# A change to a kernel

A Trainium2 kernel in raw Bass. Each change is traced through the code before it is run; then its result is given, and at the end why.

## The inputs

The reference program's inputs, by name, type and shape:

~~~text
x: float32 [16, 64, 128]
ctx_1024: float32 [16, 64, 128]
mask_BxS2_ik0: int32 [16, 64]
L0_xattn_w_q: float32 [128, 128]
L0_xattn_w_kv: float32 [128, 256]
L0_xattn_w_proj: float32 [128, 128]
L0_xattn_b_proj: float32 [128]
L0_xattn_g_x: float32 [128]
L0_xattn_b_x: float32 [128]
L0_xattn_g_kv: float32 [128]
L0_xattn_b_kv: float32 [128]
L0_ffn_Wq: float32 [16, 128, 64]
L0_ffn_Wk: float32 [16, 128, 64]
L0_ffn_Wv: float32 [16, 8, 128, 64]
L0_ffn_Wo: float32 [16, 8, 64, 128]
L0_ffn_Wsel_v: float32 [16, 8, 128]
L0_ffn_Wsel_o: float32 [16, 8, 128]
L0_ffn_ln1_g: float32 [128]
L0_ffn_ln1_b: float32 [128]
L0_ffn_ln2_g: float32 [128]
L0_ffn_ln2_b: float32 [128]
L0_ffn_W1: float32 [128, 512]
L0_ffn_b1: float32 [512]
L0_ffn_W2: float32 [512, 128]
L0_ffn_b2: float32 [128]
~~~

## The kernel

This version passes the check below. Parts that the changes do not touch are left out, as marked.

~~~python
from contextlib import ExitStack
import numpy as np
import concourse.bass as bass
from concourse import mybir
F32 = mybir.dt.float32
F32R = mybir.dt.float32r
BF16 = mybir.dt.bfloat16
I32 = mybir.dt.int32
ALU = mybir.AluOpType
ACT = mybir.ActivationFunctionType
AX_X = mybir.AxisListType.X
P = 128
BATCH, SEQ, DIM = 16, 64, 128
TILES = BATCH * SEQ // P
XH, XD = 16, 8
H, HD, E = 16, 64, 8
HP = H // 2
NROT, HALF_ROT = 32, 16
# ... lines 19 to 24 stand in the diff
FILL = 1e9
BIG = 1e30
C_ID, C_BLK, C_COS, C_SIN, C_RANK, C_END = 0, 128, 132, 164, 196, 204
def constants():
    c = np.zeros((P, C_END), np.float32)
# ... lines 30 to 40 left out
    for pair in range(2):
        for e in range(E):
            for half in range(2):
                rows = (row // 32 == 2 * pair + half) & (row % 32 < 8 * SPLITS) & (row % 8 == e)
                sel[rows, pair, e, half * HD:(half + 1) * HD] = 1
# ... lines 46 to 51 left out
    assert not fill.any()
    return c, sel.reshape(P, 2 * E * P), np.stack(parts)
class Count:
    def __init__(self, sem, per, first=0):
# ... lines 56 to 61 stand in the diff
        self.att, self.rc, self.o, self.oT, self.X, self.X0, self.X1 = att, rc, o, oT, X, X0, X1
def build(nc, x, ctx_in, mask, w_q, w_kv, w_proj, b_proj, g_x, b_x, g_kv, b_kv, Wq, Wk, Wv, Wo,
          Wsel_v, Wsel_o, ln1_g, ln1_b, ln2_g, ln2_b, W1, b1, W2, b2, const, const_sel, const_fill, const_idb, out):
    st = ExitStack()
    with st:
        def sb(name, shape, dt=F32):
# ... lines 68 to 73 stand in the diff
        cos_t, sin_t = cst[:, C_COS:C_COS + NROT], cst[:, C_SIN:C_SIN + NROT]
        rank_t = cst[:, C_RANK:C_RANK + E]
        identb = sb("identb", [P, P], BF16)
        fill_row = sb("fill_row", [SPLITS, P], BF16)
        masked = sb("masked", [SPLITS, TILES, P], BF16)
        wq_sb = sb("wq_sb", [P, DIM])
        wkv_sb = sb("wkv_sb", [P, 2 * DIM])
        wproj_sb = sb("wproj_sb", [P, DIM])
# ... lines 82 to 85 left out
        COL = {n: cols[:, k:k + 1] for k, n in enumerate(
            ["g_x", "b_x", "g_kv", "b_kv", "ln1_g", "ln1_b", "b2"])}
        b1_sb = cols[:, 8:12]
        rows = sb("rows", [P, 3, DIM])
        powers = sb("powers", [P, 2 * TILES])
        eps_t = sb("eps_t", [P, 2 * TILES])
        x_all = sb("x_all", [P, TILES, DIM])
        c_all = sb("c_all", [P, TILES, DIM])
        src_all, x2_all = c_all, x_all
        keep_k = sb("keep_k", [P, TILES, P], BF16)
        oT_all = sb("oT_all", [P, HP, TILES * P])
# ... lines 97 to 107 left out
        x_p = sb("x_p", [P, XH, SEQ])
# ... lines 109 to 116 left out
        x2_s = sb("x2_s", [P, DIM])
        src_s = sb("src_s", [P, DIM])
# ... lines 119 to 133 left out
        go_r = sb("go_r", [P, H, E])
        q_bd = sb("q_bd", [P, HP, 2, 2, SEQ])
        f_mx = sb("f_mx", [P, H])
        att = sb("att", [P, H, P])
# ... lines 138 to 146 stand in the diff
            wv_hi = sb_1("wv_hi", [P, H, E * HD], F32R)
            wv_lo = sb_1("wv_lo", [P, H, E * HD], F32R)
            qk = sb_1("qk", [P, 2 * H, HD])
            kT = sb_1("kT", [P, HP, P])
            p_f = sb_1("p_f", [P, H, SEQ])
        with ExitStack() as arrival:
            big_w = arrival.enter_context(nc.sbuf_tensor("big_w", [P, H, E * HD], F32))
# ... lines 154 to 159 left out
        o_sb = x_p
        gy_flat = gy[:].rearrange("p k e n -> p (k e n)")
        mask_k = gy_flat[:, 0:TILES * P].bitcast(I32).rearrange("p (t s) -> p t s", t=TILES)
        wsel_raw = gy_flat[:, TILES * P:TILES * P + 2 * DIM].rearrange("p (a d) -> p a d", a=2)
        sel = x_att[:, 0:8, :].rearrange("p h s -> p (h s)").bitcast(BF16).rearrange("p (a m) -> p a m", m=P)
        W1_sb = x_att[:, 8:12, :].rearrange("p h s -> p (h s)")
        W2_sb = x_att[:, 12:16, :]
        ps = st.enter_context(nc.psum_tensor("ps", [P, 8, 512], F32))
        Y = [ps[:, 0, :], ps[:, 1, :]]
        A = ps[:, 2:4, :].rearrange("p a b -> p (a b)")
        T = ps[:, 4:6, :].rearrange("p a b -> p (a b)")
        X = ps[:, 6:8, :].rearrange("p a b -> p (a b)")
# ... lines 172 to 175 left out
        beside_room = Room(
# ... lines 177 to 182 left out
            X=T, X0=ps[:, 4, :], X1=ps[:, 5, :])
        def at_room(j):
            return beside_room if isinstance(j, int) and j == 1 else room
        loads = {n: sem("ld_" + n) for n in
# ... lines 187 to 209 left out
        f_y, f_vg, f_es = sem("f_y", H), sem("f_vg", H), sem("f_es", 3 * H // 2)
        STEPS = HP * E
        VEC_LOADS, FF_LOADS = 5, 11
        p_res, p_bc, p_gm, p_fin = sem("p_res"), sem("p_bc", STEPS), sem("p_gm", STEPS), sem("p_fin", STEPS)
# ... lines 214 to 219 stand in the diff
            return sum(on_dve(t) == dve for t in range(s + 1))
        p_lo = {dve: sem("p_lo_dve" if dve else "p_lo_pool", lows(STEPS - 1, dve)) for dve in (True, False)}
# ... lines 222 to 232 stand in the diff
        x_tok = x.rearrange("(t b) s d -> (b s) t d", b=2)
        ctx_tok = ctx_in.rearrange("(t b) s d -> (b s) t d", b=2)
        out_tok = out.rearrange("(t b) s d -> (b s) t d", b=2)
        wv_cols = Wv.rearrange("h e d p -> d h e p")
        wo_part = [w[:, :, :].rearrange("p (a b) n -> p a (b n)", b=2).rearrange("p a (e n) -> p a e n", e=E)
                   for w in (wo_hi, wo_lo)]
        wo_view = big_w[:, :, :].rearrange("p (a b) n -> p a (b n)", b=2).rearrange("p a (e n) -> p a e n", e=E)
        wv_view = wv_raw.rearrange("p h (e n) -> p h e n", e=E)
# ... lines 241 to 252 stand in the diff
            sp.dma_start(x_all[:], x_tok).then_inc(loads["x"].sem, 16)
            sp.dma_start(c_all[:], ctx_tok).then_inc(loads["ctx"].sem, 16)
            def column(name, a, load):
                sp.dma_start(COL[name], a.rearrange("(p o) -> p o", o=1)).then_inc(loads[load].sem, 16)
            def row(k, a, load):
                sp.dma_start(rows[:, k, :], a.rearrange("(o d) -> o d", o=1).broadcast_to([P, DIM])).then_inc(
                    loads[load].sem, 16)
            sp.dma_start(cst[:], const).then_inc(loads["const"].sem, 16)
            for name, a in [("g_x", g_x), ("b_x", b_x), ("g_kv", g_kv), ("b_kv", b_kv)]:
                column(name, a, "vec")
            for dst, a in [(wq_sb, w_q), (wkv_sb, w_kv), (wproj_sb, w_proj)]:
                sp.dma_start(dst[:], a).then_inc(loads["xw"].sem, 16)
            m_row = mask.rearrange("(o t b) s -> o t (b s)", o=1, b=2)
            sp.dma_start(mask_k, m_row.broadcast_to([P, TILES, P])).then_inc(loads["mask"].sem, 16)
            sp.dma_start(fill_row[:], const_fill).then_inc(loads["const"].sem, 16)
            row(0, b_proj, "vec")
            sp.dma_start(wsel_raw[:, 0, :], Wsel_v.rearrange("h e d -> (h e) d")).then_inc(loads["wsel"].sem, 16)
            sp.dma_start(wsel_raw[:, 1, :], Wsel_o.rearrange("h e d -> (h e) d")).then_inc(loads["wsel"].sem, 16)
            sp.dma_start(Wq_sb[:], Wq.rearrange("h d p -> d h p")).then_inc(loads["qk"].sem, 16)
            sp.dma_start(Wk_sb[:], Wk.rearrange("h d p -> d h p")).then_inc(loads["qk"].sem, 16)
            for k in range(4):
                for h in range(4 * k, 4 * k + 4):
                    sp.dma_start(wv_view[:, h], wv_cols[:, h]).then_inc(ld_wv[k].sem, 16)
            sp.dma_start(identb[:], const_idb).then_inc(loads["idb"].sem, 16)
            for name, a in [("ln1_g", ln1_g), ("ln1_b", ln1_b), ("b2", b2)]:
                column(name, a, "ff")
            for k in range(4):
                sp.dma_start(b1_sb[:, k:k + 1], b1[P * k:P * k + P].rearrange("(p o) -> p o", o=1)).then_inc(
                    loads["ff"].sem, 16)
            row(1, ln2_g, "ff")
            row(2, ln2_b, "ff")
            sp.wait_ge(xs_pv.sem, xs_pv.at(TILES - 1))
            sp.dma_start(sel, const_sel.rearrange("p (a m) -> p a m", m=P)).then_inc(loads["sel"].sem, 16)
            sp.dma_start(W1_sb, W1).then_inc(loads["ff"].sem, 16)
            sp.dma_start(W2_sb, W2.rearrange("(k p) n -> p k n", p=P)).then_inc(loads["ff"].sem, 16)
            for k in range(4):
                sp.wait_ge(f_y.sem, f_y.at(TILES - 1, 4 * k + 4))
                for hp in (2 * k, 2 * k + 1):
# ... lines 291 to 300 stand in the diff
                r = at_room(j)
                pe.wait_ge(xs_hat.sem, xs_hat.at(j))
                pe.transpose(r.X0[:, 0:P], r.hat[:, 0, :], ident)
                pe.transpose(r.X0[:, P:2 * P], r.hat[:, 1, :], ident).then_inc(xs_tp.sem, 1)
            def x_project(j):
# ... lines 306 to 308 left out
                pe.matmul(r.X0[:, 0:P], r.nT[:, 1, :], wkv_sb[:, DIM:], start=True, stop=True)
                pe.matmul(r.X0[:, 3 * P:4 * P], wkv_sb[:, 0:DIM], r.nT[:, 1, :],
                          start=True, stop=True).then_inc(xs_proj.sem, 1)
            def x_scores(j, half):
                r = at_room(j)
                def fill(c):
                    return pe.matmul(r.X[:, 512 * c:512 * c + 512], fill_row[:],
                                     masked[:, j, :].unsqueeze(1).broadcast_to([SPLITS, 4, P]), start=True,
                                     stop=False, skip_group_check=True)
                def four_heads(g):
                    for k in range(4):
                        pair, b = k // 2, k % 2
                        at = SEQ * (2 * (2 * g + pair) + b)
                        mm = pe.matmul(r.X[:, at:at + SEQ],
# ... lines 323 to 339 left out
            def x_ptrans(j):
                r = at_room(j)
                pe.wait_ge(xs_e.sem, xs_e.at(j))
                for k in range(8):
                    mm = pe.transpose(r.X[:, P * k:P * k + P], r.p[:, 2 * k:2 * k + 2, :].rearrange(
                        "p h s -> p (h s)"), ident)
                mm.then_inc(xs_pt.sem, 1)
            def x_values(j, half):
# ... lines 348 to 350 left out
                for h in range(XH // 2 * half, XH // 2 * (half + 1)):
                    mm = pe.matmul(r.X0[:, (XD + 1) * h:(XD + 1) * (h + 1)], r.att[:, h, :], r.v[:, h, :],
                                   start=True, stop=True)
                if half == 1:
                    mm.then_inc(xs_pv.sem, 1)
            def x_otrans(j):
                r = at_room(j)
                pe.wait_ge(xs_o.sem, xs_o.at(j))
                pe.transpose(r.X1[:, 0:P], r.o[:, :, :].rearrange("p h d -> p (h d)"), ident).then_inc(xs_ot.sem, 1)
# ... lines 360 to 369 left out
            def f_project(i):
# ... lines 371 to 376 left out
                for w, dst, done in ((Wq_sb, T, f_q), (Wk_sb, A, f_k)):
                    for c in range(2):
                        mm = pe.matmul(dst[:, 512 * c:512 * c + 512], srcT[:],
# ... lines 380 to 392 left out
            def f_turn(i, half, dst, done):
                pe.wait_ge(f_ra.sem, f_ra.at(i, 2 * half + 2))
                for k in range(8):
                    mm = pe.transpose(dst[:, P * k:P * k + P],
# ... lines 397 to 407 left out
            def f_scores(i, half):
# ... lines 409 to 411 left out
                for k in range(HP // 2 * half, HP // 2 * (half + 1)):
                    for b in range(2):
                        at = SEQ * (2 * k + b)
                        mm = pe.matmul(A[:, at:at + SEQ], q_bd[:, k, b].rearrange("p h s -> p (h s)"),
# ... lines 416 to 418 left out
            def f_ptrans(i):
                pe.wait_ge(f_e.sem, f_e.at(i))
                for k in range(8):
                    mm = pe.transpose(T[:, P * k:P * k + P], p_f[:, 2 * k:2 * k + 2, :].rearrange(
                        "p h s -> p (h s)"), ident)
                mm.then_inc(f_pt.sem, 1)
            def f_gtrans(i):
# ... lines 426 to 429 left out
                for q in range(QUADS):
                    mm = pe.transpose(x1[:, P * (q + 2):P * (q + 3)],
                                      go3[:, q].rearrange("p h s e -> p (h s e)"), identb[:])
                mm.then_inc(f_gt.sem, 1)
            def d_values(i, half):
# ... lines 435 to 439 left out
                for h in range(H // 2 * half, H // 2 * (half + 1)):
                    mm = pe.matmul(ps[:, 2 + h // 7, (HD + 1) * (h % 7):(HD + 1) * (h % 7 + 1)],
# ... lines 442 to 444 left out
            def d_otrans(i):
                pe.wait_ge(f_on.sem, f_on.at(i))
                for k in range(HP):
                    mm = pe.transpose(T[:, P * k:P * k + P],
# ... lines 449 to 464 left out
            pe.wait_ge(loads["const"].sem, 32)
            pe.wait_ge(loads["xw"].sem, 48)
# ... lines 467 to 475 left out
            pe.wait_ge(loads["wsel"].sem, 32)
            pe.transpose(Y[0][:, 0:P], wsel_raw[:, 0, :], ident)
            pe.transpose(Y[0][:, P:2 * P], wsel_raw[:, 1, :], ident).then_inc(set_t.sem, 1)
# ... lines 479 to 481 left out
            pe.wait_ge(loads["qk"].sem, 32)
            pe.wait_ge(wv_split.sem, 4)
            pe.wait_ge(wv_split_dve.sem, 4)
            pe.wait_ge(loads["idb"].sem, 16)
# ... lines 486 to 495 left out
            def experts(hf, beside):
                pe.wait_ge(p_res.sem, p_res.at(hf))
                for t in range(HT):
                    pe.matmul(acc[hf][:, P * t:P * t + P], z2_t[:, t, :], ident, start=(t == 0), stop=False,
                              skip_group_check=True)
                for s in range(AHEAD):
                    spread(hf, s)
                for s in range(STEPS):
                    if s + AHEAD < STEPS:
                        spread(hf, s + AHEAD)
                    if hf == 0 and s % (STEPS // WO_PIECES) == 0:
                        pe.wait_ge(wo_split.sem, s // (STEPS // WO_PIECES) + 1)
                    hi, lo = [w[:, s // E, s % E, :] for w in wo_part]
                    pe.wait_ge(p_hi.sem, p_hi.at(hf, s + 1))
                    pe.matmul(acc[hf], lo, g_hi[:, s % 4, :], start=False, stop=False, skip_group_check=True)
                    pe.matmul(acc[hf], hi, g_hi[:, s % 4, :], start=False, stop=False, skip_group_check=True)
                    wait_low(pe, hf, s)
                    pe.matmul(acc[hf], hi, g_lo[:, s % 4, :], start=False, stop=(s == STEPS - 1),
# ... lines 514 to 555 stand in the diff
                for b in range(2):
                    act.activation(dst[64 * b:64 * b + 64, :, 64 * b:64 * b + 64],
                                   src[64 * b:64 * b + 64, :].rearrange("p (h s) -> p h s", s=SEQ),
                                   ACT.Copy).then_inc(done.sem, 1)
            def x_norm(j):
                r = at_room(j)
                act.wait_ge(xs_tp.sem, xs_tp.at(j))
                act.activation(r.nT[:, 0, :], r.X0[:, 0:P], ACT.Identity, bias=COL["b_x"],
                               scale=COL["g_x"]).then_inc(xs_n.sem, 1)
                act.activation(r.nT[:, 1, :], r.X0[:, P:2 * P], ACT.Identity, bias=COL["b_kv"],
                               scale=COL["g_kv"]).then_inc(xs_n.sem, 1)
# ... lines 567 to 574 left out
            def x_ot_copy(j):
                r = at_room(j)
                act.wait_ge(xs_ot.sem, xs_ot.at(j))
                act.activation(r.oT[:], r.X1[:, 0:P], ACT.Copy).then_inc(xs_otc.sem, 1)
            def g_src(g):
# ... lines 580 to 582 left out
                act.activation(srcT_next[:], X1[:, 3 * P:4 * P], ACT.Copy).then_inc(g_srcT.sem, 1)
            def g_logit(g):
                act.wait_ge(g_g.sem, g_g.at(g))
                act.activation(lg_e[:].rearrange("p h e -> p (h e)"), X1[:, P:3 * P], ACT.Exp,
                               scale=-1.0).then_inc(g_lg.sem, 1)
            def f_take(i):
                if not first(i):
                    act.wait_ge(f_y.sem, f_y.at(i, 0))
                act.activation(srcT[:], srcT_next[:], ACT.Copy).then_inc(f_srcT.sem, 1)
                act.activation(srcT_hi[:], srcT_next[:], ACT.Copy).then_inc(f_srcT.sem, 1)
# ... lines 593 to 596 left out
                act.activation(gate[:], gate_next[:], ACT.Copy).then_inc(f_gate.sem, 1)
            def f_q_out(i):
                act.wait_ge(f_q.sem, f_q.at(i))
                act.activation(qk[:, 0:H, :].rearrange("p h s -> p (h s)"), T, ACT.Copy).then_inc(f_qkev.sem, 1)
            def f_k_out(i):
                act.wait_ge(f_k.sem, f_k.at(i))
                act.activation(qk[:, H:2 * H, :].rearrange("p h s -> p (h s)"), A, ACT.Copy).then_inc(f_qkev.sem, 1)
            def f_q_copy(i):
                act.wait_ge(f_qt.sem, f_qt.at(i))
                for a in range(2):
                    act.activation(q_bd[64 * a:64 * a + 64, :, :, a, :],
                                   A[64 * a:64 * a + 64, :].rearrange("p (k b s) -> p k b s", k=HP, b=2),
                                   ACT.Copy).then_inc(f_qb.sem, 1)
            def f_k_copy(i):
                act.wait_ge(f_kt.sem, f_kt.at(i))
                act.activation(kT[:].rearrange("p k s -> p (k s)"), T, ACT.Copy).then_inc(f_kb.sem, 1)
# ... lines 613 to 618 left out
            def f_gt_copy(i):
                act.wait_ge(f_gt.sem, f_gt.at(i))
                act.activation(goT_all[:, :, bass.ds(i * P, P)],
                               X1.bitcast(BF16)[:, 2 * P:(QUADS + 2) * P].rearrange("p (q t) -> p q t", q=QUADS),
                               ACT.Copy).then_inc(f_got.sem, 1)
            def d_ot_copy(i):
                act.wait_ge(f_ot.sem, f_ot.at(i))
                act.activation(oT_all[:, :, bass.ds(i * P, P)], T.rearrange("p (h t) -> p h t", h=HP),
                               ACT.Copy).then_inc(f_otev.sem, 1)
            def round_wo(k):
                act.wait_ge(ld_wo[k // 2].sem, 64)
                act.activation(wo_hi[:, 2 * k:2 * k + 2, :], big_w[:, 2 * k:2 * k + 2, :], ACT.Copy).then_inc(
# ... lines 631 to 643 left out
            act.wait_ge(loads["vec"].sem, 16 * VEC_LOADS)
            act.wait_ge(set_pool.sem, 1)
            def round_wv(lo, hi):
                for k in range(lo, hi):
                    act.wait_ge(ld_wv[k // 2].sem, 64)
                    act.activation(wv_hi[:, 2 * k:2 * k + 2, :], wv_raw[:, 2 * k:2 * k + 2, :],
                                   ACT.Copy).then_inc(wv_rounded.sem, 1)
# ... lines 651 to 661 left out
            act.activation(wsel_sb[:], Y[0][:, 0:2 * P], ACT.Copy).then_inc(ready_w.sem, 1)
# ... lines 663 to 665 left out
            with act.Fori(1, TILES - 2) as i:
                tile(i, i - 1, i + 1, i + 2)
            tile(TILES - 2, TILES - 3, TILES - 1, None)
            tile(TILES - 1, TILES - 2, None, None)
            round_wo(2)
            round_wo(3)
            def experts(hf, beside):
                for s in range(STEPS):
                    act.wait_ge(p_gm.sem, p_gm.at(hf, s + 1))
                    if s >= 4:
                        act.wait_ge(p_fin.sem, p_fin.at(hf, s - 3))
# ... lines 677 to 702 stand in the diff
                for j in range(lo, hi):
                    dve.bn_stats(x_bn[:, 0, j, :], x_all[:, j, :]).then_inc(xs_bn.sem, 1)
                    dve.bn_stats(x_bn[:, 1, j, :], c_all[:, j, :]).then_inc(xs_bn.sem, 1)
                dve.wait_ge(xs_bn.sem, 2 * hi)
                for j in range(lo, hi):
                    for k in range(2):
                        dve.bn_aggr(x_mv[:, k, j, :], x_bn[:, k, j, :]).then_inc(xs_mv.sem, 1)
            def x_center(j):
                r = at_room(j)
                dve.tensor_scalar(r.hat[:, 0, :], x_all[:, j, :], x_mv[:, 0, j, 0:1], x_r[:, 0, bass.ds(j, 1)],
                                  ALU.subtract, ALU.mult).then_inc(xs_hat.sem, 1)
                dve.tensor_scalar(r.hat[:, 1, :], c_all[:, j, :], x_mv[:, 1, j, 0:1], x_r[:, 1, bass.ds(j, 1)],
                                  ALU.subtract, ALU.mult).then_inc(xs_hat.sem, 1)
            def x_bias(j):
                if not first(j):
                    dve.wait_ge(fs_src.sem, fs_src.at(j, 0))
                dve.tensor_tensor(x2_s[:], x_all[:, j, :], rows[:, 0, :], ALU.add).then_inc(xs_b.sem, 1)
            def x_blocks(j):
# ... lines 721 to 723 left out
                dve.tensor_tensor(r.qd[:].rearrange("p b a h s -> p b (a h) s"), q.broadcast_to([P, 2, 4, SEQ]),
                                  head_block.rearrange("p (o h q) -> p o h q", o=1, q=1).broadcast_to([P, 2, 4, SEQ]),
                                  ALU.mult).then_inc(xs_qk.sem, 1)
                dve.tensor_tensor(r.kT[:], r.X0[:, 3 * P:4 * P], keep_k[:, j, :], ALU.mult).then_inc(xs_qk.sem, 1)
                dve.tensor_scalar(r.v[:, :, 0:XD], r.X0[:, 0:P].rearrange("p (h d) -> p h d", d=XD), 1.0, None,
                                  ALU.mult).then_inc(xs_qk.sem, 1)
            def x_soft(j):
# ... lines 731 to 735 left out
                dve.tensor_tensor(r.p[:], s, r.mx[:].unsqueeze(2).broadcast_to([P, XH, SEQ]),
                                  ALU.subtract).then_inc(xs_sub.sem, 1)
            def x_divide(j):
# ... lines 739 to 743 left out
                dve.tensor_tensor(r.o[:], o[:, :, 0:XD], r.rc[:].unsqueeze(2).broadcast_to([P, XH, XD]),
                                  ALU.mult).then_inc(xs_o.sem, 1)
            def x_end(j):
# ... lines 747 to 749 left out
                dve.tensor_tensor(x2_s[:], r.X1[:, P:2 * P], x2_s[:], ALU.add).then_inc(xs_x2.sem, 1)
                dve.wait_ge(xs_x2.sem, xs_x2.at(j))
                dve.bn_stats(f_bn[:], x2_s[:]).then_inc(fs_bn.sem, 1)
                dve.wait_ge(fs_bn.sem, fs_bn.at(j))
                dve.tensor_scalar(x2_all[:, j, :], x2_s[:], 1.0, None, ALU.mult)
                dve.bn_aggr(f_mv[:], f_bn[:]).then_inc(fs_mv.sem, 1)
# ... lines 756 to 871 left out
            dve.wait_ge(loads["x"].sem, 16)
            dve.wait_ge(loads["ctx"].sem, 16)
            x_stats(0, HEAD_TILES)
            dve.wait_ge(loads["mask"].sem, 16)
# ... lines 876 to 880 left out
            dve.wait_ge(loads["const"].sem, 32)
# ... lines 882 to 886 left out
            dve.wait_ge(loads["vec"].sem, 16 * VEC_LOADS)
# ... lines 888 to 890 left out
            for k in range(4):
                dve.wait_ge(wv_rounded.sem, k + 1)
                dve.tensor_tensor(wv_lo[:, 2 * k:2 * k + 2, :], wv_raw[:, 2 * k:2 * k + 2, :],
                                  wv_hi[:, 2 * k:2 * k + 2, :].bitcast(F32), ALU.subtract).then_inc(wv_split_dve.sem, 1)
# ... lines 895 to 900 left out
            for step in g_top2(0, None):
                step()
            dve.wait_ge(xs_r.sem, xs_r.at(1))
            tile(0, None, 1, 2)
            with dve.Fori(1, TILES - 2) as i:
                tile(i, i - 1, i + 1, i + 2)
            tile(TILES - 2, TILES - 3, TILES - 1, None)
            tile(TILES - 1, TILES - 2, None, None)
            def wo_low(k):
# ... lines 910 to 950 stand in the diff
                                  ALU.subtract).then_inc(p_lo[True].sem, 1)
            def experts(hf, beside):
                for s in range(STEPS + 2):
                    if s < STEPS:
                        dve.wait_ge(p_bc.sem, p_bc.at(hf, s + 1))
                        if s >= 4:
                            wait_low(dve, hf, s - 4)
                        dve.tensor_tensor(g_ring[s % 4], BC[s % 3], oT_all[:, s // E, hf * HTOK:(hf + 1) * HTOK],
                                          ALU.mult).then_inc(p_gm.sem, 1)
                    if s >= 2 and on_dve(s - 2):
                        low(hf, s - 2)
                    if s in beside:
                        beside[s]()
            for k in range(2):
                wo_low(k)
            dve.tensor_copy(z2_t, src_all[:, 0:HT, :]).then_inc(p_res.sem, 1)
            dve.wait_ge(f_es.sem, f_es.at(TILES - 1))
# ... lines 968 to 976 stand in the diff
                t = slice(lo, hi)
                var, ve, r = x_mv[:, :, t, 1], x_ve[:, :, t], x_r[:, :, t]
                width = hi - lo
                eps = eps_t[:, 0:2 * width].rearrange("p (a t) -> p a t", a=2)
                power = powers[:, 0:2 * width].rearrange("p (a t) -> p a t", a=2)
                pool.wait_ge(xs_mv.sem, 2 * hi)
                pool.tensor_tensor(ve, var, eps, ALU.add).then_inc(xs_r.sem, 1)
                for k, (dst, a, b, op) in enumerate((
                        (r, ve, power, ALU.pow), (ve[:, 0], var[:, 0], r[:, 0], ALU.mult),
                        (ve[:, 0], ve[:, 0], r[:, 0], ALU.mult), (ve[:, 0], ve[:, 0], eps[:, 0], ALU.add),
                        (ve[:, 0], ve[:, 0], power[:, 0], ALU.pow), (r[:, 0], ve[:, 0], r[:, 0], ALU.mult))):
                    pool.wait_ge(xs_r.sem, xs_r.at(n, k + 1))
                    pool.tensor_tensor(dst, a, b, op).then_inc(xs_r.sem, 1)
            def f_rstd(j):
                pool.wait_ge(fs_mv.sem, fs_mv.at(j))
                pool.tensor_tensor(f_ve[:, 0:1], f_mv[:, 1:2], eps_t[:, 0:1], ALU.add).then_inc(fs_r.sem, 1)
                pool.wait_ge(fs_r.sem, fs_r.at(j, 1))
                pool.tensor_tensor(f_ve[:, 1:2], f_ve[:, 0:1], powers[:, 0:1], ALU.pow).then_inc(fs_r.sem, 1)
            def g_gates(g):
                pool.wait_ge(g_top.sem, g_top.at(g))
                pool.tensor_tensor(oh1[:], oh1[:], oh2[:], ALU.add).then_inc(g_gate.sem, 1)
# ... lines 998 to 1000 left out
                pool.tensor_tensor(gate_next[:].rearrange("p a h e -> p (a h) e"), oh1[:], sg[:],
                                   ALU.mult).then_inc(g_gate.sem, 1)
            def f_rot_add(i, half):
                h, a = HALF_ROT, slice(H * half, H * half + H)
                pool.wait_ge(f_rot.sem, f_rot.at(i, 2 * half + 2))
                pool.tensor_tensor(qk[:, a, 0:h], rot_c[:, a, 0:h], rot_s[:, a, h:2 * h], ALU.add).then_inc(f_ra.sem, 1)
                pool.tensor_tensor(qk[:, a, h:2 * h], rot_c[:, a, h:2 * h], rot_s[:, a, 0:h],
                                   ALU.add).then_inc(f_ra.sem, 1)
            def f_expert_sum(i, pair):
                g = gy[:, 2 * (pair % 2):2 * (pair % 2) + 2]
                pool.wait_ge(f_vg.sem, f_vg.at(i, 2 * pair + 2))
                pool.tensor_tensor(g[:, :, 0:4, :], g[:, :, 0:4, :], g[:, :, 4:8, :], ALU.add).then_inc(f_es.sem, 1)
                pool.wait_ge(f_es.sem, f_es.at(i, 3 * pair + 1))
                pool.tensor_tensor(g[:, :, 0:2, :], g[:, :, 0:2, :], g[:, :, 2:4, :], ALU.add).then_inc(f_es.sem, 1)
                pool.wait_ge(f_es.sem, f_es.at(i, 3 * pair + 2))
                if pair == 0 and not first(i):
                    pool.wait_ge(f_pv.sem, f_pv.at(i, 0))
                pool.tensor_tensor(v[:, 2 * pair:2 * pair + 2, 0:HD], g[:, :, 0, :], g[:, :, 1, :],
                                   ALU.add).then_inc(f_es.sem, 1)
            def tile(i, d, g, x):
# ... lines 1021 to 1024 left out
                for pair in range(H // 2):
                    if pair == 6 and g is not None:
                        g_gates(g)
                    f_expert_sum(i, pair)
            pool.memset(powers[:], -0.5)
            pool.memset(eps_t[:], EPS)
# ... lines 1031 to 1038 left out
            x_rstd(1, HEAD_TILES, TILES)
            for k in range(4, 8):
                pool.wait_ge(wv_rounded.sem, k + 1)
                pool.tensor_tensor(wv_lo[:, 2 * k:2 * k + 2, :], wv_raw[:, 2 * k:2 * k + 2, :],
                                   wv_hi[:, 2 * k:2 * k + 2, :].bitcast(F32), ALU.subtract).then_inc(wv_split.sem, 1)
            f_rstd(0)
            g_gates(0)
            tile(0, None, 1, 2)
            with pool.Fori(1, TILES - 2) as i:
# ... lines 1048 to 1059 stand in the diff
                        pool.wait_ge(p_hi.sem, p_hi.at(hf, s + 1))
                        pool.tensor_tensor(g_lo[:, s % 4, :], g_ring[s % 4], g_hi[:, s % 4, :].bitcast(F32),
# ... lines 1062 to 1073 stand in the diff
        "L0_ffn_ln2_b", "L0_ffn_W1", "L0_ffn_b1", "L0_ffn_W2", "L0_ffn_b2"]
def kernel(**inputs):
    import concourse.bacc as bacc
    import ml_dtypes
# ... lines 1078 to 1089 left out
    args.append(nc.dram_tensor("out_0", (BATCH, SEQ, DIM), F32, kind="ExternalOutput").ap())
# ... lines 1091 to 1093 left out
~~~

## The check

Each version is built for the chip and then run in the instruction-level simulator with its race detector on. The run must end, and the outputs must be finite and agree with the reference within bounds. A version can fail by a data race, a semaphore race, a deadlock, NaN or inf, wrong values, a read of memory that it has not written, or a refusal by the build. The simulator fills memory that was never written with NaN and refuses most reads of bytes that still belong to an earlier tile.

## Change 1, to the kernel above

~~~diff
--- before.py
+++ after.py
@@ -19,6 +19,8 @@
 FF = 512
 HALVES, HTOK = 2, 512
 HT = HTOK // P
+QUARTERS, QTOK = 4, 256
+QT = QTOK // P
 QUADS = H // 4
 SPLITS = 3
 EPS = 1e-5
@@ -56,6 +58,14 @@
         self.sem, self.per, self.first = sem, per, first
     def at(self, i, k=None):
         return i * self.per + (self.per if k is None else k) + self.first
+class QuarterCount:
+    def __init__(self, shared, last, per):
+        self.shared, self.last, self.per = shared, last, per
+    def of(self, n):
+        return self.last if n == QUARTERS - 1 else self.shared
+    def at(self, n, k=None):
+        before = 0 if n == QUARTERS - 1 else n * self.per
+        return self.of(n), before + (self.per if k is None else k)
 class Room:
     def __init__(self, hat, nT, kT, v, qd, p, mx, att, rc, o, oT, X, X0, X1):
         self.hat, self.nT, self.kT, self.v, self.qd, self.p, self.mx = hat, nT, kT, v, qd, p, mx
@@ -68,6 +78,8 @@
             return st.enter_context(nc.sbuf_tensor(name, shape, dt))
         def sem(name, per=1, first=0):
             return Count(st.enter_context(nc.semaphore(name)), per, first)
+        def quarter_sem(name, per=1):
+            return QuarterCount(st.enter_context(nc.semaphore(name)), st.enter_context(nc.semaphore(name + "_last")), per)
         cst = sb("cst", [P, C_END])
         ident = cst[:, C_ID:C_ID + P]
         head_block = cst[:, C_BLK:C_BLK + 4]
@@ -138,9 +150,9 @@
         v = sb("v", [P, H, HD + 1])
         gy = sb("gy", [P, 4, E, HD])
         f_rc = sb("f_rc", [P, H])
-        tail_bn = sb("tail_bn", [P, 2, HT, 6])
-        tail_mv = sb("tail_mv", [P, 2, HT, 2])
-        tail_ve = sb("tail_ve", [P, 2, 2, HT])
+        tail_bn = sb("tail_bn", [P, 2, QUARTERS, QT, 6])
+        tail_mv = sb("tail_mv", [P, 2, QUARTERS, QT, 2])
+        tail_ve = sb("tail_ve", [P, 2, QUARTERS, 2, QT])
         with ExitStack() as phase_1:
             def sb_1(name, shape, dt=F32):
                 return phase_1.enter_context(nc.sbuf_tensor(name, shape, dt))
@@ -214,6 +226,8 @@
         wo_rounded, wo_split, p_hi = sem("wo_rounded"), sem("wo_split"), sem("p_hi", STEPS)
         WO_PIECES = H // 2
         AHEAD = 4
+        def beside_steps(at, tail):
+            return dict(zip([s + 31 * n for n in range(2) for s in at], tail(0) + tail(1)))
         def on_dve(s):
             return s % 3 == 0
         def lows(s, dve):
@@ -222,11 +236,11 @@
         def wait_low(engine, hf, s):
             done = p_lo[on_dve(s)]
             engine.wait_ge(done.sem, done.at(hf, lows(s, on_dve(s))))
-        t_acc, t_rt, t_bn, t_mv, t_r = sem("t_acc"), sem("t_rt"), sem("t_bn", HT), sem("t_mv", HT), sem("t_r", 2)
-        t_z, t_zt, t_y1, t_h, t_relu = sem("t_z", HT + 1), sem("t_zt"), sem("t_y1"), sem("t_h", 4), sem("t_relu", 4)
-        t_o, t_z2, t_z2t = sem("t_o"), sem("t_z2"), sem("t_z2t")
-        u_bn, u_mv, u_r, u_z = sem("u_bn", HT), sem("u_mv", HT), sem("u_r", 2), sem("u_z", HT + 1)
-        u_g, u_b, u_out, u_st = sem("u_g"), sem("u_b"), sem("u_out"), sem("u_st", 16)
+        t_acc, t_rt, t_bn, t_mv, t_r = quarter_sem("t_acc"), quarter_sem("t_rt"), quarter_sem("t_bn", QT), quarter_sem("t_mv", QT), quarter_sem("t_r", 2)
+        t_z, t_zt, t_y1, t_h, t_relu = quarter_sem("t_z", QT), quarter_sem("t_zt"), quarter_sem("t_y1"), quarter_sem("t_h", 4), quarter_sem("t_relu", 4)
+        t_o, t_z2, t_z2t = quarter_sem("t_o"), quarter_sem("t_z2"), quarter_sem("t_z2t")
+        u_bn, u_mv, u_r, u_x2 = quarter_sem("u_bn", QT), quarter_sem("u_mv", QT), quarter_sem("u_r", 2), sem("u_x2")
+        u_g, u_out, u_st = quarter_sem("u_g", QT), quarter_sem("u_out", QT), quarter_sem("u_st", 16)
         block = st.enter_context(nc.Block())
         def first(i):
             return isinstance(i, int) and i == 0
@@ -241,12 +255,15 @@
         g_ring = [gy[:, k, :, :].rearrange("p e n -> p (e n)") for k in range(4)]
         acc = [ps[:, 0, :], ps[:, 5, :]]
         BC = [ps[:, 1, :], ps[:, 6, :], ps[:, 7, :]]
-        TA = ps[:, 4, :]
-        TH = [ps[:, 2, :], ps[:, 3, :]]
+        def tail_banks(n):
+            a, h0, h1 = (1, 6, 7) if n == QUARTERS - 1 else (4, 2, 3)
+            return ps[:, a, 0:QTOK], [ps[:, h0, 0:QTOK], ps[:, h1, 0:QTOK]]
+        def columns(n):
+            return slice(n % 2 * QTOK, (n % 2 + 1) * QTOK)
         att_flat, bd_flat = att[:, :, :].rearrange("p h s -> p (h s)"), q_bd[:].rearrange("p a b c s -> p (a b c s)")
         r1T, y1T, z2T = att_flat[:, 0:HTOK], att_flat[:, HTOK:2 * HTOK], att_flat[:, 2 * HTOK:3 * HTOK]
         hT = bd_flat.rearrange("p (k t) -> p k t", k=4)
-        z_t = x_p[:, 0:8, :].rearrange("p h s -> p (h s)").rearrange("p (t d) -> p t d", t=HT)
+        z_t = x_p[:, 0:8, :].rearrange("p h s -> p (h s)")
         z2_t = x_qd[:].rearrange("p b a h s -> p (b a h s)").rearrange("p (t d) -> p t d", t=HT)
         @block.sync
         def _(sp):
@@ -291,10 +308,11 @@
                     for b in range(2):
                         sp.dma_start(wo_view[64 * b:64 * b + 64, hp],
                                      Wo[2 * hp + b].rearrange("e p n -> p e n")).then_inc(ld_wo[k].sem, 16)
-            with sp.Fori(0, HALVES) as hf:
-                sp.wait_ge(u_out.sem, u_out.at(hf))
-                sp.dma_start(out_tok[:, bass.ds(hf * HT, HT), :], x_all[:, bass.ds(hf * HT, HT), :]).then_inc(u_st.sem, 16)
-            sp.wait_ge(u_st.sem, u_st.at(HALVES - 1))
+            for n in range(QUARTERS):
+                sp.wait_ge(*u_out.at(n))
+                sp.dma_start(out_tok[:, n * QT:(n + 1) * QT, :], x_all[:, n * QT:(n + 1) * QT, :]).then_inc(u_st.of(n), 16)
+            sp.wait_ge(*u_st.at(QUARTERS - 2))
+            sp.wait_ge(*u_st.at(QUARTERS - 1))
         @block.tensor
         def _(pe):
             def x_transpose(j):
@@ -514,42 +532,46 @@
                               skip_group_check=True).then_inc(p_fin.sem, 1)
                     if s in beside:
                         beside[s]()
-            def turn_back(src, ready, hf, done):
-                pe.wait_ge(ready.sem, ready.at(hf))
-                for t in range(HT):
-                    mm = pe.transpose(TA[:, P * t:P * t + P], src(t), ident)
-                mm.then_inc(done.sem, 1)
-            def tail_rows(hf):
-                turn_back(lambda t: r1T[:, P * t:P * t + P], t_acc, hf, t_rt)
-            def tail_columns(hf):
-                turn_back(lambda t: z_t[:, t, :], t_z, hf, t_zt)
-            def tail_last(hf):
-                turn_back(lambda t: z2T[:, P * t:P * t + P], t_z2, hf, t_z2t)
-            def tail_hidden(hf, k):
+            def turn_back(src, ready, n, done):
+                pe.wait_ge(*ready.at(n))
+                for t in range(QT):
+                    mm = pe.transpose(tail_banks(n)[0][:, P * t:P * t + P], src[:, P * t:P * t + P], ident)
+                mm.then_inc(done.of(n), 1)
+            def tail_rows(n):
+                if n > 0:
+                    pe.wait_ge(*u_g.at(n - 1 if n < QUARTERS - 1 else n - 2))
+                turn_back(r1T[:, columns(n)], t_acc, n, t_rt)
+            def tail_columns(n):
+                turn_back(z_t[:, columns(n)], t_z, n, t_zt)
+            def tail_last(n):
+                turn_back(z2T[:, columns(n)], t_z2, n, t_z2t)
+            def tail_hidden(n, k):
                 if k == 0:
-                    pe.wait_ge(t_y1.sem, t_y1.at(hf))
+                    pe.wait_ge(*t_y1.at(n))
                 if k >= 2:
-                    pe.wait_ge(t_relu.sem, t_relu.at(hf, k - 1))
-                pe.matmul(TH[k % 2], W1_sb[:, P * k:P * k + P], y1T, start=True, stop=True).then_inc(t_h.sem, 1)
-            def tail_second(hf, k):
-                pe.wait_ge(t_relu.sem, t_relu.at(hf, k + 1))
-                mm = pe.matmul(TA, W2_sb[:, k, :], hT[:, k, :], start=(k == 0), stop=(k == 3))
+                    pe.wait_ge(*t_relu.at(n, k - 1))
+                pe.matmul(tail_banks(n)[1][k % 2], W1_sb[:, P * k:P * k + P], y1T[:, columns(n)], start=True,
+                          stop=True).then_inc(t_h.of(n), 1)
+            def tail_second(n, k):
+                pe.wait_ge(*t_relu.at(n, k + 1))
+                mm = pe.matmul(tail_banks(n)[0], W2_sb[:, k, :], hT[:, k, columns(n)], start=(k == 0), stop=(k == 3))
                 if k == 3:
-                    mm.then_inc(t_o.sem, 1)
-            def tail(hf):
-                return [lambda: tail_rows(hf), lambda: tail_columns(hf), lambda: tail_hidden(hf, 0),
-                        lambda: tail_hidden(hf, 1), lambda: tail_hidden(hf, 2), lambda: tail_hidden(hf, 3),
-                        lambda: tail_second(hf, 0), lambda: tail_second(hf, 1), lambda: tail_second(hf, 2),
-                        lambda: tail_second(hf, 3), lambda: tail_last(hf)]
+                    mm.then_inc(t_o.of(n), 1)
+            def tail(n):
+                return [lambda: tail_rows(n), lambda: tail_columns(n), lambda: tail_hidden(n, 0),
+                        lambda: tail_hidden(n, 1), lambda: tail_hidden(n, 2), lambda: tail_hidden(n, 3),
+                        lambda: tail_second(n, 0), lambda: tail_second(n, 1), lambda: tail_second(n, 2),
+                        lambda: tail_second(n, 3), lambda: tail_last(n)]
             last = TILES - 1
             pe.wait_ge(f_got.sem, f_got.at(last))
             pe.wait_ge(loads["sel"].sem, 16)
             experts(0, {0: lambda: d_values(last, 0), 2: lambda: d_values(last, 1), 8: lambda: d_otrans(last)})
             pe.wait_ge(loads["ff"].sem, 16 * FF_LOADS)
             pe.wait_ge(f_otev.sem, f_otev.at(last))
-            experts(1, dict(zip((1, 14, 18, 20, 22, 24, 26, 28, 30, 32, 38), tail(0))))
-            for step in tail(1):
-                step()
+            experts(1, beside_steps((1, 9, 13, 14, 16, 17, 18, 19, 20, 21, 25), tail))
+            for pair in zip(tail(2), tail(3)):
+                for step in pair:
+                    step()
         @block.scalar
         def _(act):
             def on_diagonal(src, dst, done):
@@ -677,26 +699,31 @@
                     act.activation(g_hi[:, s % 4, :], g_ring[s % 4], ACT.Copy).then_inc(p_hi.sem, 1)
                     if s in beside:
                         beside[s]()
-            def tail_take(hf):
-                act.wait_ge(p_fin.sem, p_fin.at(hf))
-                act.activation(r1T, acc[hf], ACT.Copy).then_inc(t_acc.sem, 1)
-            def tail_gain(hf):
-                act.wait_ge(t_zt.sem, t_zt.at(hf))
-                act.activation(y1T, TA, ACT.Identity, bias=COL["ln1_b"], scale=COL["ln1_g"]).then_inc(t_y1.sem, 1)
-            def tail_relu(hf, k):
-                act.wait_ge(t_h.sem, t_h.at(hf, k + 1))
-                act.activation(hT[:, k, :], TH[k % 2], ACT.Relu, bias=b1_sb[:, k:k + 1]).then_inc(t_relu.sem, 1)
-            def tail(hf):
-                return [lambda: tail_gain(hf), lambda: tail_relu(hf, 0), lambda: tail_relu(hf, 1),
-                        lambda: tail_relu(hf, 2), lambda: tail_relu(hf, 3)]
+            def tail_take(n):
+                act.wait_ge(p_fin.sem, p_fin.at(n // 2))
+                act.activation(r1T[:, columns(n)], acc[n // 2][:, columns(n)], ACT.Copy).then_inc(t_acc.of(n), 1)
+            def tail_gain(n):
+                act.wait_ge(*t_zt.at(n))
+                act.activation(y1T[:, columns(n)], tail_banks(n)[0], ACT.Identity, bias=COL["ln1_b"],
+                               scale=COL["ln1_g"]).then_inc(t_y1.of(n), 1)
+            def tail_relu(n, k):
+                act.wait_ge(*t_h.at(n, k + 1))
+                act.activation(hT[:, k, columns(n)], tail_banks(n)[1][k % 2], ACT.Relu,
+                               bias=b1_sb[:, k:k + 1]).then_inc(t_relu.of(n), 1)
+            def tail(n):
+                return [lambda: tail_gain(n), lambda: tail_relu(n, 0), lambda: tail_relu(n, 1),
+                        lambda: tail_relu(n, 2), lambda: tail_relu(n, 3)]
             experts(0, {6: lambda: round_wo(4), 11: lambda: d_ot_copy(TILES - 1), 14: lambda: round_wo(5),
                         20: lambda: round_wo(6), 28: lambda: round_wo(7)})
             act.wait_ge(loads["ff"].sem, 16 * FF_LOADS)
             tail_take(0)
-            experts(1, dict(zip((18, 21, 23, 25, 27), tail(0))))
             tail_take(1)
-            for step in tail(1):
-                step()
+            experts(1, beside_steps((13, 16, 17, 18, 19), tail))
+            tail_take(2)
+            tail_take(3)
+            for pair in zip(tail(2), tail(3)):
+                for step in pair:
+                    step()
         @block.vector
         def _(dve):
             def x_stats(lo, hi):
@@ -910,41 +937,47 @@
                 dve.wait_ge(wo_rounded.sem, k + 1)
                 dve.tensor_tensor(wo_lo[:, 2 * k:2 * k + 2, :], big_w[:, 2 * k:2 * k + 2, :],
                                   wo_hi[:, 2 * k:2 * k + 2, :].bitcast(F32), ALU.subtract).then_inc(wo_split.sem, 1)
-            def tail_stats(hf, k, ready, bn, mv, done):
-                dve.wait_ge(ready.sem, ready.at(hf))
-                for t in range(HT):
-                    dve.bn_stats(tail_bn[:, k, t, :], TA[:, P * t:P * t + P]).then_inc(bn.sem, 1)
-                dve.wait_ge(bn.sem, bn.at(hf))
-                dve.tensor_copy(z_t, TA.rearrange("p (t d) -> p t d", t=HT)).then_inc(done.sem, 1)
-                for t in range(HT):
-                    dve.bn_aggr(tail_mv[:, k, t, :], tail_bn[:, k, t, :]).then_inc(mv.sem, 1)
-            def tail_center(hf, k, r, done):
-                dve.wait_ge(done.sem, done.at(hf, 1))
-                dve.wait_ge(r.sem, r.at(hf))
-                for t in range(HT):
-                    dve.tensor_scalar(z_t[:, t, :], z_t[:, t, :], tail_mv[:, k, t, 0:1],
-                                      tail_ve[:, k, 1, t:t + 1], ALU.subtract, ALU.mult).then_inc(done.sem, 1)
-            def tail_second(hf):
-                dve.wait_ge(t_o.sem, t_o.at(hf))
-                dve.scalar_tensor_tensor(out=z2T, in0=TA, scalar=COL["b2"], in1=y1T, op0=ALU.add,
-                                         op1=ALU.add).then_inc(t_z2.sem, 1)
-            def tail_gain(hf):
-                dve.wait_ge(u_z.sem, u_z.at(hf))
-                dve.tensor_tensor(z_t, z_t, rows[:, 1, :].unsqueeze(1).broadcast_to([P, HT, DIM]),
-                                  ALU.mult).then_inc(u_g.sem, 1)
-            def tail_bias(hf):
-                dve.wait_ge(u_g.sem, u_g.at(hf))
-                dve.tensor_tensor(z_t, z_t, rows[:, 2, :].unsqueeze(1).broadcast_to([P, HT, DIM]),
-                                  ALU.add).then_inc(u_b.sem, 1)
-            def tail_residual(hf):
-                dve.wait_ge(u_b.sem, u_b.at(hf))
-                dve.tensor_tensor(x_all[:, hf * HT:(hf + 1) * HT, :], z_t, x2_all[:, hf * HT:(hf + 1) * HT, :],
-                                  ALU.add).then_inc(u_out.sem, 1)
-            def tail(hf):
-                return [lambda: tail_stats(hf, 0, t_rt, t_bn, t_mv, t_z), lambda: tail_center(hf, 0, t_r, t_z),
-                        lambda: tail_second(hf), lambda: tail_stats(hf, 1, t_z2t, u_bn, u_mv, u_z),
-                        lambda: tail_center(hf, 1, u_r, u_z), lambda: tail_gain(hf), lambda: tail_bias(hf),
-                        lambda: tail_residual(hf)]
+            def tail_stats(n, k, ready, bn, mv):
+                dve.wait_ge(*ready.at(n))
+                for t in range(QT):
+                    dve.bn_stats(tail_bn[:, k, n, t, :], tail_banks(n)[0][:, P * t:P * t + P]).then_inc(bn.of(n), 1)
+                dve.wait_ge(*bn.at(n))
+                for t in range(QT):
+                    dve.bn_aggr(tail_mv[:, k, n, t, :], tail_bn[:, k, n, t, :]).then_inc(mv.of(n), 1)
+            def tail_center(n):
+                dve.wait_ge(*t_mv.at(n))
+                dve.wait_ge(*t_r.at(n))
+                for t in range(QT):
+                    dve.tensor_scalar(z_t[:, columns(n)][:, P * t:P * t + P], tail_banks(n)[0][:, P * t:P * t + P],
+                                      tail_mv[:, 0, n, t, 0:1], tail_ve[:, 0, n, 1, t:t + 1],
+                                      ALU.subtract, ALU.mult).then_inc(t_z.of(n), 1)
+            def tail_second(n):
+                dve.wait_ge(*t_o.at(n))
+                dve.scalar_tensor_tensor(out=z2T[:, columns(n)], in0=tail_banks(n)[0], scalar=COL["b2"],
+                                         in1=y1T[:, columns(n)], op0=ALU.add, op1=ALU.add).then_inc(t_z2.of(n), 1)
+            def tail_gain(n):
+                dve.wait_ge(*u_mv.at(n))
+                for t in range(QT):
+                    dve.scalar_tensor_tensor(out=z_t[:, columns(n)][:, P * t:P * t + P],
+                                             in0=tail_banks(n)[0][:, P * t:P * t + P],
+                                             scalar=tail_mv[:, 1, n, t, 0:1], in1=rows[:, 1, :], op0=ALU.subtract,
+                                             op1=ALU.mult).then_inc(u_g.of(n), 1)
+            def tail_end(n):
+                dve.wait_ge(*u_g.at(n))
+                dve.wait_ge(*u_r.at(n))
+                for t in range(QT):
+                    dve.scalar_tensor_tensor(out=x_all[:, n * QT + t, :], in0=z_t[:, columns(n)][:, P * t:P * t + P],
+                                             scalar=tail_ve[:, 1, n, 1, t:t + 1], in1=x2_all[:, n * QT + t, :],
+                                             op0=ALU.mult, op1=ALU.add).then_inc(u_out.of(n), 1)
+            def tail_bias():
+                dve.wait_ge(loads["ff"].sem, 16 * FF_LOADS)
+                dve.tensor_tensor(x2_all[:], x2_all[:], rows[:, 2, :].unsqueeze(1).broadcast_to([P, TILES, DIM]),
+                                  ALU.add).then_inc(u_x2.sem, 1)
+                dve.wait_ge(u_x2.sem, 1)
+            def tail(n):
+                return [lambda: tail_stats(n, 0, t_rt, t_bn, t_mv), lambda: tail_center(n),
+                        lambda: tail_second(n), lambda: tail_stats(n, 1, t_z2t, u_bn, u_mv),
+                        lambda: tail_gain(n), lambda: tail_end(n)]
             def low(hf, s):
                 dve.wait_ge(p_hi.sem, p_hi.at(hf, s + 1))
                 dve.tensor_tensor(g_lo[:, s % 4, :], g_ring[s % 4], g_hi[:, s % 4, :].bitcast(F32),
@@ -968,9 +1001,11 @@
             experts(0, {2: lambda: wo_low(2), 6: lambda: d_divide(TILES - 1), 9: lambda: wo_low(3),
                         15: lambda: wo_low(4), 20: lambda: wo_low(5), 27: lambda: wo_low(6), 35: lambda: wo_low(7)})
             dve.tensor_copy(z2_t, src_all[:, HT:2 * HT, :]).then_inc(p_res.sem, 1)
-            experts(1, dict(zip((6, 12, 38, 46, 50, 53, 55, 57), tail(0))))
-            for step in tail(1):
-                step()
+            tail_bias()
+            experts(1, beside_steps((4, 8, 24, 28, 29, 31), tail))
+            for pair in zip(tail(2), tail(3)):
+                for step in pair:
+                    step()
         @block.gpsimd
         def _(pool):
             def x_rstd(n, lo, hi):
@@ -1048,12 +1083,12 @@
                 tile(i, i - 1, i + 1, i + 2)
             tile(TILES - 2, TILES - 3, TILES - 1, None)
             tile(TILES - 1, TILES - 2, None, None)
-            def tail_rstd(hf, k, mv, r):
-                pool.wait_ge(mv.sem, mv.at(hf))
-                pool.tensor_tensor(tail_ve[:, k, 0, :], tail_mv[:, k, :, 1], eps_t[:, 0:HT], ALU.add).then_inc(r.sem, 1)
-                pool.wait_ge(r.sem, r.at(hf, 1))
-                pool.tensor_tensor(tail_ve[:, k, 1, :], tail_ve[:, k, 0, :], powers[:, 0:HT],
-                                   ALU.pow).then_inc(r.sem, 1)
+            def tail_rstd(n, k, mv, r):
+                pool.wait_ge(*mv.at(n))
+                pool.tensor_tensor(tail_ve[:, k, n, 0, :], tail_mv[:, k, n, :, 1], eps_t[:, 0:QT], ALU.add).then_inc(r.of(n), 1)
+                pool.wait_ge(*r.at(n, 1))
+                pool.tensor_tensor(tail_ve[:, k, n, 1, :], tail_ve[:, k, n, 0, :], powers[:, 0:QT],
+                                   ALU.pow).then_inc(r.of(n), 1)
             def experts(hf, beside):
                 for s in range(STEPS):
                     if not on_dve(s):
@@ -1062,12 +1097,13 @@
                                            ALU.subtract).then_inc(p_lo[False].sem, 1)
                     if s in beside:
                         beside[s]()
-            def tail(hf):
-                return [lambda: tail_rstd(hf, 0, t_mv, t_r), lambda: tail_rstd(hf, 1, u_mv, u_r)]
+            def tail(n):
+                return [lambda: tail_rstd(n, 0, t_mv, t_r), lambda: tail_rstd(n, 1, u_mv, u_r)]
             experts(0, {})
-            experts(1, dict(zip((6, 46), tail(0))))
-            for step in tail(1):
-                step()
+            experts(1, beside_steps((5, 29), tail))
+            for pair in zip(tail(2), tail(3)):
+                for step in pair:
+                    step()
 _INS = ["x", "ctx_1024", "mask_BxS2_ik0", "L0_xattn_w_q", "L0_xattn_w_kv", "L0_xattn_w_proj", "L0_xattn_b_proj",
         "L0_xattn_g_x", "L0_xattn_b_x", "L0_xattn_g_kv", "L0_xattn_b_kv", "L0_ffn_Wq", "L0_ffn_Wk", "L0_ffn_Wv",
         "L0_ffn_Wo", "L0_ffn_Wsel_v", "L0_ffn_Wsel_o", "L0_ffn_ln1_g", "L0_ffn_ln1_b", "L0_ffn_ln2_g",
~~~

### Trace

1. Hunks in order.
 - Constants: QUARTERS=4, QTOK=256, QT=2.
 - `QuarterCount`: one semaphore for quarters 0 to 2, another for quarter 3; `quarter_sem` makes both.
 - `tail_bn`, `tail_mv`, `tail_ve` gain a quarter index.
 - `beside_steps` places tail(0) and tail(1) inside experts(1).
 - Tail semaphores: u_z and u_b go, u_x2 comes.
 - `tail_banks`: 4,2,3 for n<3, and 1,6,7 for n=3. `columns(n)` picks half of r1T, y1T, z2T, hT and z_t.
 - SP: four stores. PE, ACT, DVE, Pool: quarter tails, with 2 and 3 interleaved after experts(1).
 - DVE: the centre reads PSUM directly, the second norm is fused, and `tail_bias` adds rows[:,2] into x2_all.

2. Counter arithmetic. `before = 0 if n == QUARTERS - 1 else n * self.per`. t_h has per=4, so n=0,1,2 wait up to 4, 8, 12 on the shared semaphore and n=3 up to 4 on the last one. t_r: the middle waits are 1, 3, 5 and 1. u_g: 2, 4, 6, and 2. Increments use `.of(n)`, so they match. Each compute semaphore has one incrementing engine, and the order 0,1,2 holds there. Could interleaving 2 with 3 let a quarter 3 increment meet a quarter 2 wait? No, the semaphores differ.

3. SP. Stores 0 to 2 add 16 each to one u_st. DMA completions are unordered, so a wait below the total would be ambiguous. The only waits are 48 (all three) and 16 on the last. Each store waits u_out at 2, 4, 6, or 2 on last, after both `tail_end` writes of that quarter. Closed.

4. Schedule keys. PE: 1,9,13,14,16,17,18,19,20,21,25 and those plus 31, ending at 56: 22 keys for 22 steps. ACT: 13,16..19 and 44,47..50: 10. DVE: 4,8,24,28,29,31 and 35,39,55,59,60,62: 12. Pool: 5,29,36,60: 4. No key repeats, and all are below STEPS=64.

5. Can these positions deadlock, quarter 0? PE at 1 needs t_acc=1, taken before ACT's experts(1). DVE at 4 needs t_rt from PE 1. Pool at 5 needs p_hi of step 5, so DVE's step 5, which follows its step 4 work. DVE at 8 needs t_r from Pool 5. PE at 9 needs t_z from DVE 8, but first `wait_low` for s=9, which DVE issues at its s=11. DVE reaches 11 with p_bc 12, spread by PE at s=8. PE passes.
 ACT at 13 needs t_zt (PE 9); its p_gm 14 needs spread 13, issued at PE s=9 before the tail step. PE 13 needs t_y1 from ACT 13, whose p_fin wait is 10, already given. PE 16 needs relu 1 (ACT 16: t_h 1 from PE 13, p_fin 13). PE 17 needs relu 2 (ACT 17: t_h 2 from PE 14). PE 20 and 21 need relu 3 and 4 (ACT 18, 19: t_h from PE 16, 17). DVE 24 needs t_o from PE 21; PE 24 needs low(24) from DVE 26, past 24. PE 25 needs t_z2 from DVE 24. DVE 28 needs PE 25, with spread 28 issued at PE 24. Pool 29 needs DVE 28 and p_hi 30, whose p_gm precedes DVE's own step at 29. DVE 31 needs Pool 29. No cycle.

6. Quarter 1 shifts by 31, so the modulo-3 ownership changes. PE 32 needs u_g=2 from DVE 29. DVE 35 needs PE 32. Pool 36 is a DVE-owned low, so only the tail step runs. PE 39 needs low(39) from DVE 41, past DVE 39, which needs Pool 36. ACT 44 needs p_gm 45 (spread 44 at PE 40, before its tail step) and p_fin 41. PE 48 needs low(48) from DVE 50; spread 50 was issued at PE 46. PE 54 needs low(54) from DVE 56, past DVE 55, which needs PE 52. DVE 59 needs PE 56; spread 59 was issued at PE 55. PE 57 needs low(57), issued in DVE 59 before the tail step there. DVE 62 needs Pool 60. No cycle.

7. Interleaved quarters 2 and 3. Every engine walks step k of 2, then of 3. PE rows(3) waits `u_g.at(1)`=4, already met, not quarter 2's, so it cannot block stats(2). PE columns(2) needs center(2), which sits behind stats(3), itself needing only rows(3). Last(2) needs DVE second(2), fed by t_o(2). Acyclic.

8. Bank 4 reuse inside a quarter. Rows write; stats and center read; PE columns wait t_z for both centre ops. ACT gain reads; PE second starts after t_relu, later on ACT's in-order queue. DVE second reads; PE last waits t_z2. Stats and gain read; next rows wait u_g. The removed copy into z_t moved the last read of the bank to gain, and the new u_g wait covers that read. Banks 2 and 3: hidden(k>=2) waits relu k-1, and the next quarter follows second(n,3), which waited relu 4.

9. Banks 1,6,7 for quarter 3: does DVE still read BC? `pe.wait_ge(p_hi.sem, p_hi.at(hf, s + 1))` at s=63 implies ACT's rounding, which waited p_gm of step 64. All BC reads are over. acc[1] is bank 5, outside the tail set; takes 2 and 3 wait p_fin=128. Takes 0 and 1 read bank 0, which experts(1) does not write in the printed lines.

10. Reused SBUF halves. Take(2) overwrites r1T half 0: ACT has waited t_h of quarters 0 and 1, which PE issued after rows. y1T half 0 is rewritten by gain(2) after t_zt(2), hence after DVE center(2), hence after second(0). hT half 0: PE second(0) precedes that t_zt. z2T half 0: DVE had waited t_z2t(0). z_t: gain overwrites it after t_z2t, later on PE than the transposes reading it; center(2) waits t_mv of quarter 2, which DVE's stats(2) raises after end(0). Half 1 goes the same way for 1 and 3, through the last semaphores.

11. `tail_bias`. x2_all is x_all, so its in-place add changes values others might read. The expert residual comes from `src_all`, which is c_all, not x_all; the stores wait u_out. It waits all FF_LOADS: 3 + 4 + 2 + 2 = 11, so rows[:,2] has landed. Then u_x2 is waited. It runs once. Gain gives (x-m)*g; end gives that times rstd plus x2+b, equal to the old formula. In `tail_end`, output and in1 coincide exactly, element for element.

12. Same-engine reads on DVE: bn is waited before aggr, t_mv and u_mv before their pointer scalars, u_g before end. The Trainium skill's vector page warns that such a scalar is stale when the very next op reads it with no semaphore between. Pool waits `*r.at(n, 1)` between its two ops. Operands: the fused ops have one PSUM tensor, one SBUF tensor and [P,1] scalars, all from partition 0, which the PSUM page allows. Pool touches only SBUF, shapes [P,2].

13. Resources: SBUF grows by 48+16+16 floats, 320 bytes. Tail semaphores go from 21 to 39; some declarations are left out.

14. Weighing. No fault emerges. The riskiest new access is quarter 3's PE write into banks 1,6,7, closed by the step 63 p_hi wait; next is the bank 4 handover, closed by `pe.wait_ge(*u_g.at(...))`. The forecast is a pass, with the remaining doubt on left-out lines and resource totals.

Verdict before the run: it passes the check (chance of passing: 90 in 100).

### Result

The version passed the check.

## Why change 1 passed

A near version deadlocked:

~~~text
DeadlockException: Deadlock detected!
simulate(): machine quiescent with 61 timeline(s) still parked — deadlock:
  core 0 I-2081: parked on SemWait { wait: SyncWait { sync_type: semaphore, id: 207, ant_name: Some("t_relu"), wait_mode: sem_ge_imm, wait_value: Some(13), wait_reg: None }, receive_overhead_ns: 29 }
  core 0 I-2753: parked on SemWait { wait: SyncWait { sync_type: semaphore, id: 206, ant_name: Some("t_h"), wait_mode: sem_ge_imm, wait_value: Some(14), wait_reg: None }, receive_overhead_ns: 8 }
[cut]
~~~

From that version to this one (the hunks that bear on the fault; 4 others are left out):

~~~diff
--- before.py
+++ after.py
@@ -59,4 +59,12 @@
     def at(self, i, k=None):
         return i * self.per + (self.per if k is None else k) + self.first
+class QuarterCount:
+    def __init__(self, shared, last, per):
+        self.shared, self.last, self.per = shared, last, per
+    def of(self, n):
+        return self.last if n == QUARTERS - 1 else self.shared
+    def at(self, n, k=None):
+        before = 0 if n == QUARTERS - 1 else n * self.per
+        return self.of(n), before + (self.per if k is None else k)
 class Room:
     def __init__(self, hat, nT, kT, v, qd, p, mx, att, rc, o, oT, X, X0, X1):
@@ -71,4 +79,6 @@
         def sem(name, per=1, first=0):
             return Count(st.enter_context(nc.semaphore(name)), per, first)
+        def quarter_sem(name, per=1):
+            return QuarterCount(st.enter_context(nc.semaphore(name)), st.enter_context(nc.semaphore(name + "_last")), per)
         cst = sb("cst", [P, C_END])
         ident = cst[:, C_ID:C_ID + P]
@@ -227,9 +237,9 @@
             done = p_lo[on_dve(s)]
             engine.wait_ge(done.sem, done.at(hf, lows(s, on_dve(s))))
-        t_acc, t_rt, t_bn, t_mv, t_r = sem("t_acc"), sem("t_rt"), sem("t_bn", QT), sem("t_mv", QT), sem("t_r", 2)
-        t_z, t_zt, t_y1, t_h, t_relu = sem("t_z", QT), sem("t_zt"), sem("t_y1"), sem("t_h", 4), sem("t_relu", 4)
-        t_o, t_z2, t_z2t = sem("t_o"), sem("t_z2"), sem("t_z2t")
-        u_bn, u_mv, u_r, u_x2 = sem("u_bn", QT), sem("u_mv", QT), sem("u_r", 2), sem("u_x2")
-        u_g, u_out, u_st = sem("u_g", QT), sem("u_out", QT), sem("u_st", 16)
+        t_acc, t_rt, t_bn, t_mv, t_r = quarter_sem("t_acc"), quarter_sem("t_rt"), quarter_sem("t_bn", QT), quarter_sem("t_mv", QT), quarter_sem("t_r", 2)
+        t_z, t_zt, t_y1, t_h, t_relu = quarter_sem("t_z", QT), quarter_sem("t_zt"), quarter_sem("t_y1"), quarter_sem("t_h", 4), quarter_sem("t_relu", 4)
+        t_o, t_z2, t_z2t = quarter_sem("t_o"), quarter_sem("t_z2"), quarter_sem("t_z2t")
+        u_bn, u_mv, u_r, u_x2 = quarter_sem("u_bn", QT), quarter_sem("u_mv", QT), quarter_sem("u_r", 2), sem("u_x2")
+        u_g, u_out, u_st = quarter_sem("u_g", QT), quarter_sem("u_out", QT), quarter_sem("u_st", 16)
         block = st.enter_context(nc.Block())
         def first(i):
@@ -537,14 +548,14 @@
             def tail_hidden(n, k):
                 if k == 0:
-                    pe.wait_ge(t_y1.sem, t_y1.at(n))
+                    pe.wait_ge(*t_y1.at(n))
                 if k >= 2:
-                    pe.wait_ge(t_relu.sem, t_relu.at(n, k - 1))
+                    pe.wait_ge(*t_relu.at(n, k - 1))
                 pe.matmul(tail_banks(n)[1][k % 2], W1_sb[:, P * k:P * k + P], y1T[:, columns(n)], start=True,
-                          stop=True).then_inc(t_h.sem, 1)
+                          stop=True).then_inc(t_h.of(n), 1)
             def tail_second(n, k):
-                pe.wait_ge(t_relu.sem, t_relu.at(n, k + 1))
+                pe.wait_ge(*t_relu.at(n, k + 1))
                 mm = pe.matmul(tail_banks(n)[0], W2_sb[:, k, :], hT[:, k, columns(n)], start=(k == 0), stop=(k == 3))
                 if k == 3:
-                    mm.then_inc(t_o.sem, 1)
+                    mm.then_inc(t_o.of(n), 1)
             def tail(n):
                 return [lambda: tail_rows(n), lambda: tail_columns(n), lambda: tail_hidden(n, 0),
@@ -691,13 +702,13 @@
             def tail_take(n):
                 act.wait_ge(p_fin.sem, p_fin.at(n // 2))
-                act.activation(r1T[:, columns(n)], acc[n // 2][:, columns(n)], ACT.Copy).then_inc(t_acc.sem, 1)
+                act.activation(r1T[:, columns(n)], acc[n // 2][:, columns(n)], ACT.Copy).then_inc(t_acc.of(n), 1)
             def tail_gain(n):
-                act.wait_ge(t_zt.sem, t_zt.at(n))
+                act.wait_ge(*t_zt.at(n))
                 act.activation(y1T[:, columns(n)], tail_banks(n)[0], ACT.Identity, bias=COL["ln1_b"],
-                               scale=COL["ln1_g"]).then_inc(t_y1.sem, 1)
+                               scale=COL["ln1_g"]).then_inc(t_y1.of(n), 1)
             def tail_relu(n, k):
-                act.wait_ge(t_h.sem, t_h.at(n, k + 1))
+                act.wait_ge(*t_h.at(n, k + 1))
                 act.activation(hT[:, k, columns(n)], tail_banks(n)[1][k % 2], ACT.Relu,
-                               bias=b1_sb[:, k:k + 1]).then_inc(t_relu.sem, 1)
+                               bias=b1_sb[:, k:k + 1]).then_inc(t_relu.of(n), 1)
             def tail(n):
                 return [lambda: tail_gain(n), lambda: tail_relu(n, 0), lambda: tail_relu(n, 1),
~~~

The place most likely to break is the interleaving in `for pair in zip(tail(2), tail(3)):`. The line that keeps it right is `return self.last if n == QUARTERS - 1 else self.shared`, together with `before = 0` for the last quarter.

The near version used one `Count` per name, so `at(n, k)` assumed every increment of quarter 2 came before any of quarter 3. After quarters 0 and 1, t_h and t_relu are both 8. PE issues hidden(2,0), (3,0), (2,1) and (3,1), so t_h is 12. ACT relu(2,0) waits for 9 and lifts t_relu to 9. That admits hidden(2,2), so t_h is 13.

Then relu(3,0) (wait 13) and relu(2,1) (wait 10) run, so t_relu is 11. Now hidden(3,2) waits for t_relu 13 and relu(3,1) waits for t_h 14. These are exactly the two printed waits, and neither can be met. The message gives values but no engines; the code's order supplies those.

In this version quarter 3 waits `t_relu_last` for 1 and `t_h_last` for 2. Each is met by its own quarter's increments, in order. The rule comes from the code: a cumulative threshold holds only if increments arrive in the order it assumes.

On a chip. No chip run of this version is shown, and a pass in the simulator leaves that open.

The trace in hindsight. Step 2 decided it, asking about quarters 2 and 3 and closing on separate semaphores; step 7 added the order, but did not walk the t_h and t_relu exchange.

Step 5 is false in "DVE reaches 11 with p_bc 12, spread by PE at s=8": `spread(hf, s + AHEAD)` issues index 11 at s=7. Its conclusion stands.

Step 12 is false in "the fused ops have one PSUM tensor, one SBUF tensor": in `tail_end` both `z_t` and `x2_all` are in SBUF. Both start at partition 0, so the vector page's quadrant warning does not apply.

The pass settles the build's space and semaphore totals left open in step 13. The bodies of `spread` and parts of the setup are left out, so steps 5, 6 and 9 rested partly on them.

To carry over. When iterations that shared cumulative semaphores are interleaved, replay the actual increment order against every threshold of the form i * per + k, on both sides of each mutual handshake; a later iteration needs its own semaphore or thresholds that match the interleaved order.
